# A change to a kernel

A Trainium2 kernel in raw Bass. Each change is traced through the code before it is run; then its result is given, and at the end why.

## The inputs

The reference program's inputs, by name, type and shape:

~~~text
x: float32 [8, 256, 512]
ctx_2048: float32 [8, 256, 512]
L0_xattn_Wi: float32 [1536, 16]
L0_xattn_bi: float32 [16]
L0_xattn_Wf: float32 [1536, 16]
L0_xattn_bf: float32 [16]
L0_xattn_ln_scale: float32 [512]
L0_ffn_w_gate: float32 [2048, 512]
L0_ffn_w_up: float32 [2048, 512]
L0_ffn_w_down: float32 [512, 2048]
~~~

## The kernel

This version passes the check below. Parts that the changes do not touch are left out, as marked.

~~~python
import concourse.bass as bass
from concourse import mybir
from contextlib import ExitStack
F32 = mybir.dt.float32
BF16 = mybir.dt.bfloat16
I32 = mybir.dt.int32
FP8 = mybir.dt.float8e4
ALU = mybir.AluOpType
ACT = mybir.ActivationFunctionType
AX = mybir.AxisListType
P = 128
B, S, E = 8, 256, 512
NH, DH = 16, 32
HC = E // P
HPC = P // DH
NCH = S // P
INNER = 2048
IC = INNER // P
TILES = B * NCH
MXB = 32
VW = DH + 1
SPLIT = 3
DROW = 32
DCN = 6
GK = 2 * NH
UN = 1024
UB = UN // MXB
XB = NCH * E // MXB
LN_EPS = 1e-5
EPS = 1e-6
NEG = -1e30
D_MAX = 1e18
EXPO = 0x7F800000
W_UNIT = 2.0 ** -4
INV_W = float(252 << 23)
W_SLOPE = 2.0 ** 22 * 0.8125
W_BASE = 2.0 ** 23 * 0.5625 * W_UNIT
W_LOW = -6.0 * W_UNIT
W_HIGH = (2.0 ** 23 * 2.1875 + 6.0) * W_UNIT
INV_A = float((254 - 4) << 23)
ACT_MAX = 7.5 * 2.0 ** -6
W_OUT = 1.0 / (4.0 * W_UNIT)
A_OUT = 16.0
PW = 1024
PC = PW // E
PK = PW // P
PB = PW // MXB
DVE_PRE, DVE_LINKS, FFN_LINKS, POOL_PRE, POOL_LINKS = 4, 17, 6, 2, 6
class Stage:
    def __init__(self, sem, per):
        self.sem, self.per = sem, per
    def at(self, step, k):
        return step * self.per + k + 1
    def two_back(self, step, k):
        first = isinstance(step, int) and step == 0
        return self.at(step, max(k - 1, 0) if first else k - 1)
    def unit(self, w):
        return self.at(w, 1)
    def unit_before(self, w, n):
        return self.at(0, 0) if isinstance(w, int) and w < n else self.at(w, 1 - n)
class Chain:
    def __init__(self, eng, sem, per):
        self.eng, self.sem, self.per = eng, sem, per
        self.base = self.k = self.before = 0
    def link(self, ins):
        self.tag(ins)
        self.wait()
    def tag(self, ins):
        self.k += 1
        ins.then_inc(self.sem, 1)
    def wait(self):
        self.eng.wait_ge(self.sem, self.base + self.k)
    def enter(self, rounds):
        if self.k:
            self.before, self.k = self.k, 0
        self.base = rounds * self.per + self.before
    def again(self):
        assert self.k == self.per, self.k
        self.k = 0
    def leave(self, rounds):
        self.base, self.k = self.before + rounds * self.per, 0
def kernel_body(nc, x, ctx_in, wi, bi, wf, bf, ln_scale, w_gate, w_up, w_down,
# ... lines 83 to 87 left out
    wu_v = w_up.rearrange("(b t p) h -> b p t h", p=P, t=2)
    wd_v = w_down.rearrange("(t p) (b k) -> b p t k", p=P, k=S)
    wi_v = wi.rearrange("(c p) n -> p c n", p=P)
    wf_v = wf.rearrange("(c p) n -> p c n", p=P)
    stages = []
    with ExitStack() as st:
        def sb(name, shape, dt=F32):
            return st.enter_context(nc.sbuf_tensor(name, shape, dt))
        def sem(name):
            return st.enter_context(nc.semaphore(name))
        def stage(name, per=1):
            stages.append(Stage(sem(name), per))
            return stages[-1]
        x1_dram = nc.dram_tensor("x1_scratch", [TILES, P, E], F32, kind="Internal").ap()
        gs_dram = nc.dram_tensor("gate_split_scratch", [2 * SPLIT, P, S], BF16, kind="Internal").ap()
        g5_dram = nc.dram_tensor("gate_carry_scratch", [P, P], F32, kind="Internal").ap()
# ... lines 104 to 106 left out
        hot = sb("hot", [P, HC], BF16)
        brow = sb("brow", [1, GK])
        cen = sb("cen", [P, P])
        lns = sb("lns", [P, E])
        mhalf = sb("mhalf", [P, NCH])
        wbase = sb("wbase", [P, 1])
# ... lines 113 to 118 left out
        def early_part(i):
            return early[:, i * NCH * E:(i + 1) * NCH * E].rearrange("p (c e) -> p c e", c=NCH)
# ... lines 121 to 138 left out
        Sst = [sb(f"Sst{p}", [P, HC, VW]) for p in range(2)]
        vp = [sb(f"vp{p}", [P, NCH, NH, VW]) for p in range(2)]
        vw = sb("vw", [P, NH, VW])
        DC = [sb(f"DC{n}", [P, HC * P]) for n in range(DCN)]
        hf = [sb(f"hf{p}", [P, NCH, NH, VW]) for p in range(2)]
        wgt = vw[:, :, :].rearrange("p h d -> p (h d)")[:, 0:3 * HC * GK].rearrange("p (c k) -> p c k", k=GK)
        ones = qs[0][:, 0:NCH, :].rearrange("p a t -> p (a t)")
        gn = qs[1][:, :, :].rearrange("p (a c) t -> p a c t", a=2)
# ... lines 147 to 150 left out
        fc, nms, e2, wj, g5 = mn, ab, ig, f2, ab[:, 0:P]
        spl = hf[0][:, :, :, :].rearrange("p c h d -> p (c h d)")[:, 0:SPLIT * S].bitcast(BF16) \
            .rearrange("p (s t) -> p s t", t=S)
        sm = sb("sm", [P, 5, NCH, NH])
        st2 = sb("st2", [P, NCH, 6])
        mv2 = sb("mv2", [P, NCH, 2])
# ... lines 157 to 176 left out
        def spent(i):
            return kTa[:, i, :, :].rearrange("p a b -> p (a b)")
# ... lines 179 to 189 left out
        psA = st.enter_context(nc.psum_tensor("psA", [P, HPC, 512], F32))
        psB = [st.enter_context(nc.psum_tensor(f"psB{i}", [P, 512], F32)) for i in range(2)]
        psC = [st.enter_context(nc.psum_tensor(f"psC{i}", [P, 512], F32)) for i in range(2)]
        const_ld = sem("const_ld")
        pool_init = sem("pool_init")
        dve_init = sem("dve_init")
# ... lines 196 to 202 left out
        dve_ffn_step = sem("dve_ffn_step")
        pool_pre_step = sem("pool_pre_step")
        pool_step = sem("pool_step")
        act_gate_step = sem("act_gate_step")
        act_step = sem("act_step")
        x_ld = [sem(f"x_ld{p}") for p in range(2)]
        c_ld = [sem(f"c_ld{p}") for p in range(2)]
        st_ready = stage("st_ready")
        mv_ready = stage("mv_ready")
        rs_ready = stage("rs_ready")
        qn_ready = stage("qn_ready")
        tr_done = stage("tr_done", 2)
        tr_ev = stage("tr_ev", 2)
        gate_mm = sem("gate_mm")
        gn_ready = sem("gn_ready")
        gtr_mm = sem("gtr_mm")
        ls_ready = sem("ls_ready")
        decay_ready = sem("decay_ready")
        split_ready = sem("split_ready")
        gexp_ready = sem("gexp_ready")
        g5_ready = sem("g5_ready")
        gT_mm = sem("gT_mm")
        gT_ev = sem("gT_ev")
        gs_st = sem("gs_st")
        g5_st = sem("g5_st")
        w_ld = [sem(f"w_ld{p}") for p in range(2)]
        y_ready = stage("y_ready")
        pow_ready = stage("pow_ready")
        m_ready = stage("m_ready")
        wn_ready = stage("wn_ready")
        wq_ready = stage("wq_ready")
        wT_mm = stage("wT_mm")
        wT_ev = stage("wT_ev")
        d_ld = sem("d_ld")
        g5b_ld = sem("g5b_ld")
        ctc_ld = sem("ctc_ld")
        xr_ld = sem("xr_ld")
        v_mm = stage("v_mm", 2)
        vp_ready = stage("vp_ready", 2)
        vw_ready = stage("vw_ready")
        qs_ready = stage("qs_ready")
        state_mm = stage("state_mm")
        state_ev = stage("state_ev")
        qk_done = stage("qk_done", 8)
        d_mm = stage("d_mm", 8)
        d_exp = stage("d_exp", 8)
        c_ready = stage("c_ready", 8)
        h_done = stage("h_done", 8)
        inter_done = stage("inter_done")
        h_ev = stage("h_ev", 2)
        sq_ready = stage("sq_ready")
        hv_ready = stage("hv_ready")
        he_ready = stage("he_ready")
        hr_ready = stage("hr_ready")
        hn_ready = stage("hn_ready")
        x1_ready = stage("x1_ready")
        x1_st = sem("x1_st")
        mv2_ready = stage("mv2_ready")
        rs2_ready = stage("rs2_ready")
        xn_ready = stage("xn_ready")
        xc_ready = stage("xc_ready")
        xq_ready = stage("xq_ready")
        xqT_mm = stage("xqT_mm")
        xqT_ev = stage("xqT_ev")
        gate_done = stage("gate_done", 2)
        up_done = stage("up_done", 2)
        silu_done = stage("silu_done", 2)
# ... lines 270 to 281 left out
        def blocks(ap):
            return ap.rearrange("p (a b) -> p a b", b=MXB)
        def spread(ap, n, width=MXB):
            return ap.unsqueeze(2).broadcast_to([P, n, width])
        def settle(eng):
            eng.sem_inc(waits_carried, 1)
        def pipeline(chain, eng, step):
            step(0, 0, 0, True, False)
            with eng.Fori(0, B // 2 - 1) as i:
                for q in range(2):
                    if chain and q == 0:
                        chain.enter(i)
                    step(2 * i + q + 1, 1 - q, i + q, False, False)
                if chain:
                    chain.again()
            if chain:
                chain.leave(B // 2 - 1)
            step(B - 1, 1, B // 2 - 1, False, True)
        def pipeline2(chain, eng, step):
            step(0, 0, 0, True, False)
            step(1, 1, 0, False, False)
            with eng.Fori(0, B // 2 - 2) as i:
                for q in range(2):
                    if chain and q == 0:
                        chain.enter(i)
                    step(2 * i + q + 2, q, i + 1, False, False)
                if chain:
                    chain.again()
            if chain:
                chain.leave(B // 2 - 2)
            step(B - 2, 0, B // 2 - 1, False, False)
            step(B - 1, 1, B // 2 - 1, False, True)
        def after(p, n):
            return 1 - p, n + p
        @block.sync
        def _(sp):
            for s in stages:
                sp.sem_inc(s.sem, 1)
            sp.sem_inc(x1_st, 16)
            for s in out_st:
                sp.sem_inc(s, 16)
            def load_x(b, p):
                sp.dma_start(xt[p], x_v[b]).then_inc(x_ld[p], 16)
            def load_c(b, p):
                sp.dma_start(ct[p], ctx_v[b]).then_inc(c_ld[p], 16)
            def load_w(src, p, parts):
                dst = wraw[p][:, :].rearrange("p (t h) -> p t h", t=parts)
                sp.dma_start(dst, src).then_inc(w_ld[p], 16)
            load_x(0, 0)
            load_c(0, 0)
            load_w(wd_v[0], 0, HC)
            for k in range(2):
                sp.dma_start(wgt[:, :, NH * k:NH * (k + 1)], (wi_v, wf_v)[k]).then_inc(const_ld, 16)
                sp.dma_start(brow[0:1, NH * k:NH * (k + 1)],
                             (bi, bf)[k].rearrange("(a n) -> a n", a=1)).then_inc(const_ld, 16)
            load_x(1, 1)
            load_c(1, 1)
            load_w(wd_v[1], 1, HC)
            sp.dma_start(lns[:, :], ln_scale.rearrange("(a n) -> a n", a=1).broadcast_to([P, E])).then_inc(const_ld, 16)
            def pre_turn(b, p, n):
                sp.wait_ge(tr_done.sem, tr_done.at(b, 1))
                settle(sp)
                load_x(b + 2, p)
                sp.wait_ge(tr_done.sem, tr_done.at(b, 2))
                settle(sp)
                load_c(b + 2, p)
                sp.wait_ge(y_ready.sem, y_ready.unit(b))
                settle(sp)
                load_w(wd_v[b + 2], p, HC)
            with sp.Fori(0, B // 2 - 1) as i:
                for q in range(2):
                    pre_turn(2 * i + q, q, i)
            def load_gate(b):
                load_w(wg_v[b], 0, 2)
            def load_up(b):
                load_w(wu_v[b], 1, 2)
            def load_ctc(b):
                sp.dma_start(ctc[:, :], ctx_v[b][:, 0, :]).then_inc(ctc_ld, 16)
            def load_xr(b):
                sp.dma_start(xr, x_v[b]).then_inc(xr_ld, 16)
            def load_decay(b, p):
                rows = bass.ts(b, NH)
                for c in range(NCH):
                    r = DROW * (2 * p + c)
                    t = slice(c * P, (c + 1) * P)
                    sp.dma_start(movt[r:r + SPLIT, :, :].rearrange("s j (i t) -> s (j i) t", t=P),
                                 gs_dram[0:SPLIT, rows, t]).then_inc(d_ld, 16)
                    for s in range(SPLIT):
                        k = r + SPLIT + HC * s
                        sp.dma_start(statt[k:k + HC, :, :],
                                     gs_dram[SPLIT + s, rows, t].rearrange("(j i) t -> i j t", i=HC)).then_inc(d_ld, 16)
            def load_carry(b):
                for j in range(HPC):
                    src = g5_dram[bass.ts(HPC * b + j, HC), :].rearrange("i t -> (i t)").unsqueeze(0)
                    sp.dma_start(g5b[DH * j:DH * (j + 1), :, :].rearrange("p i t -> p (i t)"),
                                 src.broadcast_to([DH, HC * P])).then_inc(g5b_ld, 16)
            sp.wait_ge(y_ready.sem, y_ready.unit(B - 2))
            load_gate(0)
            sp.wait_ge(y_ready.sem, y_ready.unit(B - 1))
            load_up(0)
            load_ctc(0)
            sp.wait_ge(y_ready.sem, y_ready.unit(B))
            load_gate(1)
            sp.wait_ge(split_ready, 1)
            sp.dma_start(gs_dram.rearrange("s p t -> p s t"), spl[:, :, :]).then_inc(gs_st, 16)
            sp.wait_ge(g5_ready, 1)
            sp.dma_start(g5_dram, g5).then_inc(g5_st, 16)
            sp.wait_ge(dve_init, 1)
            sp.wait_ge(tables_ready, 2)
            sp.wait_ge(gs_st, 16)
            sp.wait_ge(g5_st, 16)
            load_decay(0, 0)
            load_carry(0)
            sp.wait_ge(y_ready.sem, y_ready.unit(B + 1))
            load_up(1)
            sp.wait_ge(tr_done.sem, tr_done.at(B - 1, 2))
            load_xr(0)
            def store_x1(b):
                sp.wait_ge(x1_ready.sem, x1_ready.at(b, 1))
                settle(sp)
                sp.dma_start(x1_dram[bass.ts(b, NCH)].rearrange("c p e -> p c e"), x1).then_inc(x1_st, 16)
            def turn(b, p, first, weights):
                sp.wait_ge(d_mm.sem, d_mm.at(b, 1))
                settle(sp)
# ... lines 406 to 434 left out
            def load_x1(t, p):
                sp.dma_start(x1r[p], x1_dram[t]).then_inc(x1_ld[p], 16)
# ... lines 437 to 450 left out
        def _(gp):
# ... lines 452 to 459 left out
            def rsqrt(chain, dst, src, tmp, mean, negmean, bias):
                settle(gp)
                nc.gpsimd.tensor_scalar(negmean, mean, -1.0, 0.0, ALU.mult, ALU.add)
                chain.link(nc.gpsimd.tensor_scalar(tmp, src, 1.0, LN_EPS, ALU.mult, ALU.add))
                chain.link(nc.gpsimd.tensor_tensor(dst, tmp, mhalf[:, 0:NCH], ALU.pow))
                return nc.gpsimd.tensor_tensor(bias, negmean, dst, ALU.mult)
            def w_back(w, p):
                gp.wait_ge(wn_ready.sem, wn_ready.unit(w))
                settle(gp)
                nc.gpsimd.tensor_tensor(blocks(wq[p][:, :]), blocks(wq[p][:, :]), spread(ws4[p][:, :], UB),
                                        ALU.mult).then_inc(wq_ready.sem, 1)
            def x_rsqrt(b):
                gp.wait_ge(mv_ready.sem, mv_ready.at(b, 1))
                gp.wait_ge(qn_ready.sem, qn_ready.at(b, 0))
                rsqrt(ch, rs1[:, :], mv[:, :, 1], rt1[:, :], mv[:, :, 0], nm1[:, :],
                      nb1[:, :]).then_inc(rs_ready.sem, 1)
            def tables():
                gp.wait_ge(dve_init, 1)
                nc.gpsimd.affine_select(out=mask[:, :], in_=mask[:, :], compare_op=ALU.is_ge, fill=NEG,
                                        base=0, pattern=[[1, P]],
                                        channel_multiplier=-1).then_inc(tables_ready, 1)
                done = 0
                for slot in range(2 * NCH):
                    for s in range(SPLIT):
                        if done:
                            gp.wait_ge(hot_step, done)
                        nc.gpsimd.affine_select(out=hot[:, :], in_=hot[:, :], compare_op=ALU.not_equal, fill=1.0,
                                                base=-(DROW * slot + SPLIT + HC * s), pattern=[[-1, HC]],
                                                channel_multiplier=1).then_inc(hot_step, 1)
                        done += 1
                nc.gpsimd.tensor_tensor(cen[:, :], cen[:, :], ident[:, :], ALU.add).then_inc(pool_init, 1)
            def gate_weights():
                gp.wait_ge(const_ld, 16 * 5)
                nc.gpsimd.tensor_tensor(wgt[:, HC:2 * HC, :], wgt[:, HC:2 * HC, :], wgt[:, 2 * HC:3 * HC, :],
                                        ALU.add).then_inc(wgt_ready, 1)
            def pre_step(b, p, n, first, last):
                if not last:
                    x_rsqrt(b + 1)
                if not first:
                    w_back(b - 1, 1 - p)
            x_rsqrt(0)
            tables()
            gate_weights()
            pipeline(ch, gp, pre_step)
            ch = Chain(gp, pool_step, 2 * POOL_LINKS)
            def head_rsqrt(b):
                var, guess, half, root = (sm[:, k] for k in (3, 4, 2, 0))
                gp.wait_ge(he_ready.sem, he_ready.at(b, 1))
                ch.link(nc.gpsimd.tensor_tensor(half, guess, guess, ALU.mult))
                ch.link(nc.gpsimd.tensor_tensor(half, half, var, ALU.mult))
                settle(gp)
                ch.link(nc.gpsimd.tensor_scalar(half, half, -0.5, 1.5, ALU.mult, ALU.add))
                nc.gpsimd.tensor_tensor(root, guess, half, ALU.mult).then_inc(hr_ready.sem, 1)
            def residual(b):
                hn = sq.rearrange("p c h d -> p c (h d)")
                gp.wait_ge(hn_ready.sem, hn_ready.at(b, 1))
                ch.link(nc.gpsimd.tensor_tensor(hn, hn, lns[:, :].unsqueeze(1).broadcast_to([P, NCH, E]), ALU.mult))
                gp.wait_ge(xr_ld, 16 * b + 16)
                gp.wait_ge(x1_st, 16 * b + 16)
                gp.wait_ge(xn_ready.sem, xn_ready.at(b, 0))
                settle(gp)
                nc.gpsimd.tensor_tensor(x1, hn, xr, ALU.add).then_inc(x1_ready.sem, 1)
            def x1_rsqrt(b):
                gp.wait_ge(mv2_ready.sem, mv2_ready.at(b, 1))
                gp.wait_ge(xn_ready.sem, xn_ready.at(b, 0))
                rsqrt(ch, rs2[:, :], mv2[:, :, 1], rt2[:, :], mv2[:, :, 0], nm2[:, :],
                      nb2[:, :]).then_inc(rs2_ready.sem, 1)
            def weigh(b, p):
                gp.wait_ge(gT_ev, 1)
                gp.wait_ge(vp_ready.sem, vp_ready.at(b, 1))
                gp.wait_ge(state_mm.sem, state_mm.at(b, 0))
                settle(gp)
                nc.gpsimd.tensor_tensor(vw[:, :, :].rearrange("p (i j) d -> p i j d", j=HPC),
                                        vp[p][:, 0, :, :].rearrange("p (i j) d -> p i j d", j=HPC),
                                        gT[:, NCH, bass.ts(b, NH)].rearrange("p (j i) -> p i j", i=HC).unsqueeze(3)
                                        .broadcast_to([P, HC, HPC, VW]), ALU.mult).then_inc(vw_ready.sem, 1)
            def carry_q(b, p):
                gp.wait_ge(g5b_ld, 16 * HPC * b + 16 * HPC)
                if not (isinstance(b, int) and b < 2):
                    gp.wait_ge(inter_done.sem, inter_done.at(b, -1))
                settle(gp)
                nc.gpsimd.tensor_tensor(qs[p][:, :, :], qTa[:, b, :, P:S], g5b[:, :, :], ALU.mult).then_inc(qs_ready.sem, 1)
            def back_x(b):
                gp.wait_ge(xc_ready.sem, xc_ready.at(b, 1))
                settle(gp)
                nc.gpsimd.tensor_tensor(blocks(xd[:, :]), blocks(xc[:, :]), spread(xs4[:, :], XB),
                                        ALU.mult).then_inc(xq_ready.sem, 1)
# ... lines 547 to 562 left out
            weigh(0, 0)
            w_back(B, 0)
            carry_q(0, 0)
            pipeline(ch, gp, step)
            def back_p(t, h):
                gp.wait_ge(q_ready.sem, q_ready.at(t, h + 1))
                gp.wait_ge(pT_mm.sem, pT_mm.two_back(t, h))
                settle(gp)
                nc.gpsimd.tensor_tensor(blocks(pd[h]), blocks(pc[h]),
                                        spread(ps4[h][:, :], PB), ALU.mult).then_inc(pq_ready.sem, 1)
            def add_x1(t, p, n):
                gp.wait_ge(x1_ld[p], 16 * n + 16)
                gp.wait_ge(out_st[p], 16 * n + 16)
                gp.wait_ge(y_ev.sem, y_ev.at(t, 1))
                settle(gp)
                nc.gpsimd.tensor_tensor(yo[p], x1r[p], ya[p], ALU.add).then_inc(y_out.sem, 1)
            head_rsqrt(B - 1)
            residual(B - 1)
            x1_rsqrt(B - 1)
            for h in range(2):
                back_p(0, h)
            back_x(B - 1)
            for h in range(2):
                back_p(1, h)
            add_x1(0, 0, 0)
            with gp.Fori(0, TILES // 2 - 1) as i:
                for p in range(2):
                    for h in range(2):
                        back_p(2 * i + 2 + p, h)
                    add_x1(2 * i + 1 + p, 1 - p, i + p)
            add_x1(TILES - 1, 1, TILES // 2 - 1)
        @block.scalar
        def _(act):
            act.preload_act_table_set("natural_log_exp_and_others")
            def x_norm(b, p):
                act.wait_ge(rs_ready.sem, rs_ready.at(b, 1))
                for c in range(NCH):
                    last = nc.scalar.activation(xt[p][:, c, :], xt[p][:, c, :], ACT.Identity, scale=rs1[:, c:c + 1],
                                                bias=nb1[:, c:c + 1])
                last.then_inc(qn_ready.sem, 1)
            def copy_T(b, k):
                act.wait_ge(tr_done.sem, tr_done.at(b, k + 1))
                for c in range(NCH):
                    last = nc.scalar.activation((qTa, kTa)[k][:, b, :, c * P:(c + 1) * P],
                                                psA[:, 2 * k + c, :].rearrange("p (i t) -> p i t", i=HC), ACT.Copy)
                last.then_inc(tr_ev.sem, 1)
            def round_const(w, p):
                act.wait_ge(pow_ready.sem, pow_ready.unit(w))
                nc.scalar.activation(wm[:, :], wm[:, :], ACT.Identity, scale=W_SLOPE,
                                     bias=wbase[:, 0:1]).then_inc(m_ready.sem, 1)
            def evac_gate_up(w, which, b):
                act.wait_ge(wT_mm.sem, wT_mm.unit(w))
                nc.scalar.activation((WgT, WuT)[which][:, :, bass.ts(b, 2 * P)],
                                     psC[1][:, :].bitcast(BF16).rearrange("p (c t) -> p c t", c=HC),
                                     ACT.Copy).then_inc(wT_ev.sem, 1)
            def evac_down(w, b):
                act.wait_ge(wT_mm.sem, wT_mm.unit(w))
                nc.scalar.activation(WdT[:, bass.ts(b, 2), :].rearrange("p a b -> p (a b)"), psC[1][:, :].bitcast(BF16),
                                     ACT.Copy).then_inc(wT_ev.sem, 1)
            def pre_step(b, p, n, first, last):
                if not last:
                    x_norm(b + 1, 1 - p)
                copy_T(b, 0)
                copy_T(b, 1)
                round_const(b, p)
                if not first:
                    evac_down(b - 1, b - 1)
# ... lines 630 to 648 left out
            def copy_v(b, p, c):
                act.wait_ge(v_mm.sem, v_mm.at(b, c + 1))
                if c == 0:
                    act.wait_ge(h_done.sem, h_done.at(b - 1, 0) if not isinstance(b, int) or b else h_done.at(0, 0))
                nc.scalar.activation(vp[p][:, c, :, 0:DH], psC[0][:, :].rearrange("p (h d) -> p h d", d=DH),
                                     ACT.Copy).then_inc(vp_ready.sem, 1)
# ... lines 655 to 666 left out
            def head_power(b):
                act.wait_ge(hv_ready.sem, hv_ready.at(b, 1))
                ch.link(nc.scalar.activation(sm[:, 4], sm[:, 3], ACT.Ln))
                nc.scalar.activation(sm[:, 4], sm[:, 4], ACT.Exp, scale=-0.5).then_inc(he_ready.sem, 1)
            def copy_state(b, p):
                if not (isinstance(b, int) and b < 2):
                    act.wait_ge(inter_done.sem, inter_done.at(b, -1))
                act.wait_ge(state_mm.sem, state_mm.at(b, 1))
                nc.scalar.activation(Sst[p][:, :, :].rearrange("p i d -> p (i d)"), psC[0][:, 0:HC * VW],
                                     ACT.Copy, scale=float(DH) ** -0.5).then_inc(state_ev.sem, 1)
            def exps(b, n):
                act.wait_ge(d_mm.sem, d_mm.at(b, n + 1))
                nc.scalar.activation(DC[n % DCN][:, :], psB[n % 2][:, :], ACT.Exp).then_inc(d_exp.sem, 1)
            def copy_h(b, p, c):
                if c == 0 and not (isinstance(b, int) and b < 2):
                    act.wait_ge(hn_ready.sem, hn_ready.at(b, -1))
                if c == 0:
                    act.wait_ge(h_done.sem, h_done.at(b, HPC))
                else:
                    act.wait_ge(inter_done.sem, inter_done.at(b, 1))
                nc.scalar.activation(hf[p][:, c, :, :].rearrange("p (i j) d -> p j i d", j=HPC),
                                     psA[:, :, 0:HC * VW].rearrange("p j (i d) -> p j i d", d=VW),
                                     ACT.Copy).then_inc(h_ev.sem, 1)
            def square(b, p):
                act.wait_ge(h_ev.sem, h_ev.at(b, 2))
                act.wait_ge(x1_ready.sem, x1_ready.at(b, 0))
                nc.scalar.activation(sq, hf[p][:, :, :, 0:DH], ACT.Square).then_inc(sq_ready.sem, 1)
            def x1_norm(b):
                act.wait_ge(rs2_ready.sem, rs2_ready.at(b, 1))
                act.wait_ge(xc_ready.sem, xc_ready.at(b, 0))
                for c in range(NCH):
                    last = nc.scalar.activation(xn[:, c, :], x1[:, c, :], ACT.Identity, scale=rs2[:, c:c + 1],
                                                bias=nb2[:, c:c + 1])
                last.then_inc(xn_ready.sem, 1)
            def evac_xq(b):
                act.wait_ge(xqT_mm.sem, xqT_mm.at(b, 1))
                nc.scalar.activation(spent_b[:, b, 0:NCH * E], psC[1][:, :].bitcast(BF16), ACT.Copy).then_inc(xqT_ev.sem, 1)
# ... lines 704 to 736 left out
            def silu(t, h):
                act.wait_ge(p_ready.sem, p_ready.at(t, h))
                act.wait_ge(gate_done.sem, gate_done.at(t, h + 1))
                nc.scalar.activation(sg, psA[:, 0:PC, :].rearrange("p a b -> p (a b)"), ACT.Silu,
                                     scale=W_OUT * A_OUT).then_inc(silu_done.sem, 1)
            def pT_copy(t, h):
                act.wait_ge(down_done.sem, down_done.two_back(t, h))
                act.wait_ge(pT_mm.sem, pT_mm.at(t, h + 1))
                nc.scalar.activation(pTs[h], psB[h][:, :].bitcast(BF16), ACT.Copy).then_inc(pT_ev.sem, 1)
            def y_copy(t, p):
                act.wait_ge(down_done.sem, down_done.at(t, 2))
                act.wait_ge(y_out.sem, y_out.at(t, 0))
                nc.scalar.activation(ya[p], psC[p][:, :], ACT.Copy,
                                     scale=(W_OUT * A_OUT) ** 2).then_inc(y_ev.sem, 1)
            def tile(t, p):
                for h in range(2):
                    pT_copy(t - 1, h)
                    silu(t, h)
                y_copy(t - 1, p)
# ... lines 756 to 769 left out
        def _(ve):
# ... lines 771 to 779 left out
            for slot in range(2 * NCH):
                nc.vector.memset(statt[DROW * slot:DROW * slot + SPLIT, :, :], 1.0)
            for p in range(2):
                last = nc.vector.memset(vp[p][:, :, :, DH:VW], 1.0)
            last.then_inc(dve_init, 1)
            ch = Chain(ve, dve_pre_step, 2 * DVE_PRE)
            def reduce_blocks(src, am):
                return nc.vector.tensor_reduce(am, src, AX.X, ALU.max, apply_absolute_value=True)
            def power(am, s4):
                return nc.vector.tensor_scalar(s4.bitcast(I32), am.bitcast(I32), EXPO, None, ALU.bitwise_and)
            def inverse(s4, inv, magic):
                return nc.vector.tensor_scalar(inv.bitcast(I32), s4.bitcast(I32), -1.0, magic, ALU.mult, ALU.add)
            def w_front(w, p, n):
                ve.wait_ge(w_ld[p], 16 * n + 16)
                ch.link(reduce_blocks(blocks(wraw[p][:, :]), wam[p][:, :]))
                ve.wait_ge(wq_ready.sem, wq_ready.unit_before(w, 2))
                ch.link(power(wam[p][:, :], ws4[p][:, :]))
                ch.link(inverse(ws4[p][:, :], winv[p][:, :], INV_W))
                nc.vector.tensor_tensor(blocks(wy[p][:, :]), blocks(wraw[p][:, :]), spread(winv[p][:, :], UB),
                                        ALU.mult).then_inc(y_ready.sem, 1)
            def w_pow(w, p):
                ve.wait_ge(y_ready.sem, y_ready.unit(w))
                ve.wait_ge(wn_ready.sem, wn_ready.unit_before(w, 1))
                nc.vector.tensor_scalar(wm[:, :].bitcast(I32), wy[p][:, :].bitcast(I32), EXPO, None,
                                        ALU.bitwise_and).then_inc(pow_ready.sem, 1)
            def w_round(w, p):
                ve.wait_ge(m_ready.sem, m_ready.unit(w))
                ch.link(nc.vector.scalar_tensor_tensor(out=wy[p][:, :], in0=wy[p][:, :], scalar=W_LOW, in1=wm[:, :],
                                                       op0=ALU.max, op1=ALU.add))
                ve.wait_ge(wT_mm.sem, wT_mm.unit_before(w, 2))
                nc.vector.scalar_tensor_tensor(out=wq[p][:, :], in0=wy[p][:, :], scalar=W_HIGH, in1=wm[:, :],
                                               op0=ALU.min, op1=ALU.subtract).then_inc(wn_ready.sem, 1)
            def x_stats(b, p, n):
                ve.wait_ge(x_ld[p], 16 * n + 16)
                ve.wait_ge(mv_ready.sem, mv_ready.at(b, 0))
                for c in range(NCH):
                    last = nc.vector.bn_stats(stt[:, c, :], xt[p][:, c, :])
                last.then_inc(st_ready.sem, 1)
                ve.wait_ge(st_ready.sem, st_ready.at(b, 1))
                ve.wait_ge(rs_ready.sem, rs_ready.at(b, 0))
                settle(ve)
                for c in range(NCH):
                    last = nc.vector.bn_aggr(mv[:, c, :], stt[:, c, :])
                last.then_inc(mv_ready.sem, 1)
            def pre_step(b, p, n, first, last):
                if not last:
                    x_stats(b + 1, *after(p, n))
                w_front(b, p, n)
                if not first:
                    w_round(b - 1, 1 - p)
                w_pow(b, p)
            x_stats(0, 0, 0)
            pipeline(ch, ve, pre_step)
            ch = Chain(ve, dve_gate_step, 0)
            ch.k = 2
            w_front(B, 0, B // 2)
            w_round(B - 1, 1)
            w_pow(B, 0)
            w_front(B + 1, 1, B // 2)
            ve.wait_ge(hot_step, 2 * NCH * SPLIT)
            nc.vector.tensor_copy(movt[:, :, :].rearrange("p j (i t) -> p j i t", t=P),
                                  hot[:, :].unsqueeze(1).unsqueeze(3).broadcast_to([P, HPC, HC, P])).then_inc(tables_ready, 1)
            ve.wait_ge(ls_ready, 1)
            ch.link(nc.vector.scalar_tensor_tensor(out=f2[:, :], in0=mn[:, :], scalar=-1.0, in1=ab[:, :],
                                                   op0=ALU.mult, op1=ALU.subtract))
            ch.link(nc.vector.tensor_tensor_scan(fc, ones, f2, 0.0, ALU.mult, ALU.add))
            ch.link(nc.vector.tensor_tensor(ga, ig, fc, ALU.subtract))
            ch.link(nc.vector.tensor_tensor_scan(gmx, ga, ga, -3e38, ALU.max, ALU.max))
            nc.vector.tensor_scalar(spl[:, 0, :], gmx, -1.0, None, ALU.mult)
            ch.link(nc.vector.tensor_scalar(ng, gmx, -1.0, None, ALU.mult))
            nc.vector.tensor_tensor(nms, ng, fc, ALU.subtract).then_inc(decay_ready, 1)
            ch.tag(nc.vector.tensor_copy(spl[:, SPLIT, :], ga))
            ch.link(nc.vector.tensor_tensor(f2, ng, spl[:, 0, :], ALU.subtract))
            ch.tag(nc.vector.tensor_tensor(fc, ga, spl[:, SPLIT, :], ALU.subtract))
            ch.link(nc.vector.tensor_copy(spl[:, 1, :], f2))
            ch.tag(nc.vector.tensor_copy(spl[:, SPLIT + 1, :], fc))
            nc.vector.tensor_tensor(spl[:, 2, :], f2, spl[:, 1, :], ALU.subtract)
            ch.wait()
            nc.vector.tensor_tensor(spl[:, SPLIT + 2, :], fc, spl[:, SPLIT + 1, :],
                                    ALU.subtract).then_inc(split_ready, 1)
            w_round(B, 0)
            w_pow(B + 1, 1)
            ch = Chain(ve, dve_step, 2 * DVE_LINKS)
            def c_mult(b, n):
                ve.wait_ge(qk_done.sem, qk_done.at(b, n + 1))
                ve.wait_ge(d_exp.sem, d_exp.at(b, n + 1))
                nc.vector.scalar_tensor_tensor(out=DC[n % DCN][:, :], in0=psA[:, n % HPC, :], scalar=float(DH) ** -0.5,
                                               in1=DC[n % DCN][:, :], op0=ALU.mult, op1=ALU.mult).then_inc(c_ready.sem, 1)
            def head_var(b, p):
# ... lines 869 to 872 left out
                ch.wait()
                low = gT[:, 0:NCH, bass.ts(b, NH)].rearrange("p c (j i) -> p c i j", i=HC)
                ch.link(nc.vector.tensor_tensor(sm[:, 1].rearrange("p c (i j) -> p c i j", j=HPC),
                                                sm[:, 0].rearrange("p c (i j) -> p c i j", j=HPC), low, ALU.max))
# ... lines 877 to 882 left out
            def head_norm(b, p):
                ve.wait_ge(hr_ready.sem, hr_ready.at(b, 1))
                nc.vector.tensor_tensor(sq.rearrange("p c h d -> p (c h) d"),
                                        hf[p][:, :, :, 0:DH].rearrange("p c h d -> p (c h) d"),
                                        spread(sm[:, 0].rearrange("p c h -> p (c h)"), NCH * NH),
                                        ALU.mult).then_inc(hn_ready.sem, 1)
            def x1_stats(b):
                ve.wait_ge(x1_ready.sem, x1_ready.at(b, 1))
                for c in range(NCH):
                    last = nc.vector.bn_stats(st2[:, c, :], x1[:, c, :])
                ch.link(last)
                settle(ve)
                for c in range(NCH):
                    last = nc.vector.bn_aggr(mv2[:, c, :], st2[:, c, :])
                last.then_inc(mv2_ready.sem, 1)
# ... lines 898 to 911 left out
            def step(b, p, n, first, last):
# ... lines 913 to 916 left out
                if not last:
                    w_front(2 * b + B + 2, 0, b + B // 2 + 1)
                w_round(2 * b + B + 1, 1)
                if not first:
# ... lines 921 to 927 left out
                if not last:
                    w_front(2 * b + B + 3, 1, b + B // 2 + 1)
                    w_round(2 * b + B + 2, 0)
                if not first:
# ... lines 932 to 969 left out
        def _(pe):
            pe.wait_ge(pool_init, 3)
            gate_out = psC[0][:, :].rearrange("p (b c k) -> p b c k", b=B, c=NCH)
            def transpose_q(b, p, first):
                pe.wait_ge(qn_ready.sem, qn_ready.at(b, 1))
                if not first:
                    pe.wait_ge(tr_ev.sem, tr_ev.at(b, -1))
                for c in range(NCH):
                    for i4 in range(HC):
                        last = nc.tensor.transpose(psA[:, c, i4 * P:(i4 + 1) * P], xt[p][:, c, i4 * P:(i4 + 1) * P],
                                                   ident[:, :])
                last.then_inc(tr_done.sem, 1)
            def transpose_k(b, p, n, first):
                pe.wait_ge(c_ld[p], 16 * n + 16)
                if not first:
                    pe.wait_ge(tr_ev.sem, tr_ev.at(b, 0))
                for c in range(NCH):
                    for i4 in range(HC):
                        last = nc.tensor.transpose(psA[:, NCH + c, i4 * P:(i4 + 1) * P],
                                                   ct[p][:, c, i4 * P:(i4 + 1) * P], ident[:, :])
                last.then_inc(tr_done.sem, 1)
            def gate_bias():
                pe.wait_ge(dve_init, 1)
                pe.wait_ge(const_ld, 16 * 5)
                pe.wait_ge(wgt_ready, 1)
                nc.tensor.matmul(psC[0][:, :].rearrange("p (a k) -> p a k", k=GK), ones[0:1, 0:P],
                                 brow[0:1, :].unsqueeze(1).broadcast_to([1, B * NCH, GK]), start=True, stop=False,
                                 skip_group_check=True)
            def gates(b):
                pe.wait_ge(tr_ev.sem, tr_ev.at(b, 2))
                settle(pe)
                for c in range(NCH):
                    for k in range(2 * HC):
                        src = (qTa if k < HC else kTa)[:, b, k % HC, c * P:(c + 1) * P]
                        last = nc.tensor.matmul(gate_out[:, b, c, :], src, wgt[:, k, :], start=False,
                                                stop=k == 2 * HC - 1, skip_group_check=True)
                return last
            def w_transpose(w, p, order):
                pe.wait_ge(wT_ev.sem, wT_ev.unit_before(w, 1))
                pe.wait_ge(wq_ready.sem, wq_ready.unit(w))
                dst = psC[1][:, :].bitcast(BF16)
                for s, d in order:
                    last = nc.tensor.transpose(dst[:, d * P:(d + 1) * P], wq[p][:, s * P:(s + 1) * P], identb[:, :])
                last.then_inc(wT_mm.sem, 1)
            rows_order = [(t * HC + c, c * 2 + t) for c in range(HC) for t in range(2)]
            cols_order = [(t * 2 + k, k * HC + t) for k in range(2) for t in range(HC)]
            def pre_step(b, p, n, first, last):
                transpose_q(b, p, first)
                transpose_k(b, p, n, first)
                if first:
                    gate_bias()
                else:
                    gates(b - 1)
                    w_transpose(b - 1, 1 - p, cols_order)
            for b in range(B):
                pre_step(b, b % 2, b // 2, b == 0, b == B - 1)
            gates(B - 1).then_inc(gate_mm, 1)
            w_transpose(B - 1, 1, cols_order)
            pe.wait_ge(gn_ready, 1)
            for k in range(2):
                for c in range(NCH):
                    last = nc.tensor.transpose(psB[0][:, k * S + c * P:k * S + (c + 1) * P], gn[:, k, c, :], ident[:, :])
            last.then_inc(gtr_mm, 1)
            def centre(b, c):
                if c == 0:
                    pe.wait_ge(state_ev.sem, state_ev.at(b, 0))
                else:
                    pe.wait_ge(vp_ready.sem, vp_ready.at(b, 1))
                settle(pe)
                for i4 in range(HC):
                    last = nc.tensor.matmul(psC[0][:, i4 * P:(i4 + 1) * P], kTa[:, b, i4, c * P:(c + 1) * P], cen[:, :],
                                            start=True, stop=True)
                last.then_inc(v_mm.sem, 1)
            def state(b):
                pe.wait_ge(ctc_ld, 16 * b + 16)
                pe.wait_ge(vp_ready.sem, vp_ready.at(b, 2))
                pe.wait_ge(vw_ready.sem, vw_ready.at(b, 1))
                for h in range(NH):
                    i4, j = divmod(h, HPC)
                    last = nc.tensor.matmul(psC[0][DH * j:DH * (j + 1), i4 * VW:(i4 + 1) * VW],
                                            ctc[:, DH * h:DH * (h + 1)], vw[:, h, :], start=True, stop=True)
                last.then_inc(state_mm.sem, 1)
            def qk(b, c):
                pe.wait_ge(h_ev.sem, h_ev.at(b, c))
                settle(pe)
                for i4 in range(HC):
                    for j in range(HPC):
                        r = slice(DH * j, DH * (j + 1))
                        last = nc.tensor.matmul(psA[:, j, i4 * P:(i4 + 1) * P], kTa[r, b, i4, c * P:(c + 1) * P],
                                                qTa[r, b, i4, c * P:(c + 1) * P], start=True, stop=True)
                        if i4 == HC - 1:
                            last.then_inc(qk_done.sem, 1)
            def decay(b, p, n):
                c, j = divmod(n, HPC)
                if n == 0:
                    pe.wait_ge(d_ld, 16 * NCH * (1 + SPLIT) * b + 16 * NCH * (1 + SPLIT))
                if not (isinstance(b, int) and b == 0 and n < 2):
                    pe.wait_ge(d_exp.sem, d_exp.at(b, n - 1))
                r = slice(DROW * (2 * p + c), DROW * (2 * p + c + 1))
                nc.tensor.matmul(psB[n % 2][:, :].rearrange("p (i t) -> p i t", i=HC), identb[:, :], mask[:, :].unsqueeze(1).broadcast_to([P, HC, P]),
                                 start=True, stop=False, skip_group_check=True)
                nc.tensor.matmul(psB[n % 2][:, :], statt[r, j, :], movt[r, j, :], start=False, stop=True,
                                 skip_group_check=True).then_inc(d_mm.sem, 1)
            def heads(b, p, n):
                c, j = divmod(n, HPC)
                if j == 0:
                    pe.wait_ge(vp_ready.sem, vp_ready.at(b, c + 1))
                pe.wait_ge(c_ready.sem, c_ready.at(b, n + 1))
                for i4 in range(HC):
                    last = nc.tensor.matmul(psA[:, j, i4 * VW:(i4 + 1) * VW], DC[n % DCN][:, i4 * P:(i4 + 1) * P],
                                            vp[p][:, c, HPC * i4 + j, :], start=i4 == 0, stop=c == 0, skip_group_check=True)
                last.then_inc(h_done.sem, 1)
            def inter(b, p):
                pe.wait_ge(state_ev.sem, state_ev.at(b, 1))
                pe.wait_ge(qs_ready.sem, qs_ready.at(b, 1))
                for i4 in range(HC):
                    for j in range(HPC):
                        r = slice(DH * j, DH * (j + 1))
                        last = nc.tensor.matmul(psA[:, j, i4 * VW:(i4 + 1) * VW], qs[p][r, i4, :], Sst[p][r, i4, :],
                                                start=False, stop=True, skip_group_check=True)
                last.then_inc(inter_done.sem, 1)
            def x_transpose(b):
                pe.wait_ge(xq_ready.sem, xq_ready.at(b, 1))
                dst = psC[1][:, :].bitcast(BF16)
                for k in range(NCH * HC):
                    last = nc.tensor.transpose(dst[:, k * P:(k + 1) * P], xd[:, k * P:(k + 1) * P], identb[:, :])
                last.then_inc(xqT_mm.sem, 1)
            def decay_qk(b, p):
                decay(b, p, 0)
                qk(b, 0)
                decay(b, p, 1)
            def step(b, p, n, first, last):
                w_transpose(2 * b + B, 0, rows_order)
                for k in range(HPC):
                    heads(b, p, k)
                decay(b, p, 4)
                decay(b, p, 5)
                centre(b, 1)
                qk(b, 1)
                if b >= 2:
                    pe.wait_ge(wT_ev.sem, wT_ev.unit(2 * b + B))
                    x_transpose(b - 2)
                state(b)
                decay(b, p, 6)
                decay(b, p, 7)
                for k in range(HPC, 2 * HPC):
                    heads(b, p, k)
                inter(b, p)
                if b >= 2:
                    pe.wait_ge(xqT_ev.sem, xqT_ev.at(b - 2, 1))
                w_transpose(2 * b + B + 1, 1, rows_order)
                if not last:
                    decay_qk(b + 1, 1 - p)
                    centre(b + 1, 0)
                    decay(b + 1, 1 - p, 2)
                    decay(b + 1, 1 - p, 3)
            pe.wait_ge(pool_init, 4)
            centre(0, 0)
            pe.wait_ge(gexp_ready, 2)
            for k in range(NCH + 1):
                src = e2[:, k * P:(k + 1) * P] if k < NCH else wj[:, 0:P]
                last = nc.tensor.transpose(psB[1][:, k * P:(k + 1) * P], src, ident[:, :])
            last.then_inc(gT_mm, 1)
            pe.wait_ge(tables_ready, 2)
            pe.wait_ge(ls_ready, 1)
            pe.wait_ge(gT_ev, 1)
            decay_qk(0, 0)
            decay(0, 0, 2)
            decay(0, 0, 3)
            for b in range(B):
                step(b, b % 2, b // 2, b == 0, b == B - 1)
            def gate(t, b, q, h):
                pe.wait_ge(silu_done.sem, silu_done.at(t, h))
                for a in range(PC):
                    for c in range(HC):
                        last = nc.tensor.matmul(psA[:, a, :], xqT[q][:, b, c * P:(c + 1) * P],
                                                WgT[:, c, h * PW + a * E:h * PW + (a + 1) * E],
                                                start=c == 0, stop=c == HC - 1)
                last.then_inc(gate_done.sem, 1)
            def up(t, b, q, h):
                pe.wait_ge(p_ready.sem, p_ready.at(t, h))
                for a in range(PC):
                    for c in range(HC):
                        last = nc.tensor.matmul(psA[:, PC + a, :], xqT[q][:, b, c * P:(c + 1) * P],
                                                WuT[:, c, h * PW + a * E:h * PW + (a + 1) * E],
                                                start=c == 0, stop=c == HC - 1)
                last.then_inc(up_done.sem, 1)
            def p_transpose(t, h):
                pe.wait_ge(pT_ev.sem, pT_ev.two_back(t, h))
                pe.wait_ge(pq_ready.sem, pq_ready.at(t, h + 1))
                dst = psB[h][:, :].bitcast(BF16)
                for k in range(PK):
                    last = nc.tensor.transpose(dst[:, k * P:(k + 1) * P], pd[h][:, k * P:(k + 1) * P], identb[:, :])
                last.then_inc(pT_mm.sem, 1)
            def down(t, p, h):
                if h == 0:
                    pe.wait_ge(y_ev.sem, y_ev.at(t, 0))
                pe.wait_ge(pT_ev.sem, pT_ev.at(t, h + 1))
                for k in range(PK):
                    last = nc.tensor.matmul(psC[p][:, :], pTs[h][:, k * P:(k + 1) * P], WdT[:, PK * h + k, :],
                                            start=h == 0 and k == 0, stop=h == 1 and k == PK - 1)
                last.then_inc(down_done.sem, 1)
            def tile(t, b, q):
                for h in range(2):
                    p_transpose(t - 1, h)
                    gate(t, b, q, h)
                    up(t, b, q, h)
                    down(t - 1, 1 - q, h)
# ... lines 1178 to 1194 left out
_INS = ['x', 'ctx_2048', 'L0_xattn_Wi', 'L0_xattn_bi', 'L0_xattn_Wf', 'L0_xattn_bf', 'L0_xattn_ln_scale',
        'L0_ffn_w_gate', 'L0_ffn_w_up', 'L0_ffn_w_down']
_OUTS = [((8, 256, 512), 'float32')]
def kernel(**inputs):
# ... lines 1199 to 1204 left out
    for name in _INS:
        a = _np.ascontiguousarray(inputs[name])
        arrays[f"in_{name}_dram"] = a
        args.append(nc.dram_tensor(f"in_{name}_dram", a.shape, _mybir.dt.from_np(a.dtype), kind="ExternalInput").ap())
    for i, (shape, dtype) in enumerate(_OUTS):
        dt = _mybir.dt.from_np(_np.dtype(dtype))
        args.append(nc.dram_tensor(f"out_{i}_dram", shape, dt, kind="ExternalOutput").ap())
# ... lines 1212 to 1215 left out
~~~

## The check

Each version is built for the chip and then run in the instruction-level simulator with its race detector on. The run must end, and the outputs must be finite and agree with the reference within bounds. A version can fail by a data race, a semaphore race, a deadlock, NaN or inf, wrong values, a read of memory that it has not written, or a refusal by the build. The simulator fills memory that was never written with NaN and refuses most reads of bytes that still belong to an earlier tile.

## Change 1, to the kernel above

~~~diff
--- before.py
+++ after.py
@@ -233,7 +233,7 @@
         wq_ready = stage("wq_ready")
         wT_mm = stage("wT_mm")
         wT_ev = stage("wT_ev")
-        d_ld = sem("d_ld")
+        d_ld = [sem(f"d_ld{c}") for c in range(NCH)]
         g5b_ld = sem("g5b_ld")
         ctc_ld = sem("ctc_ld")
         xr_ld = sem("xr_ld")
@@ -327,17 +327,10 @@
             def load_w(src, p, parts):
                 dst = wraw[p][:, :].rearrange("p (t h) -> p t h", t=parts)
                 sp.dma_start(dst, src).then_inc(w_ld[p], 16)
-            load_x(0, 0)
-            load_c(0, 0)
-            load_w(wd_v[0], 0, HC)
             for k in range(2):
-                sp.dma_start(wgt[:, :, NH * k:NH * (k + 1)], (wi_v, wf_v)[k]).then_inc(const_ld, 16)
-                sp.dma_start(brow[0:1, NH * k:NH * (k + 1)],
-                             (bi, bf)[k].rearrange("(a n) -> a n", a=1)).then_inc(const_ld, 16)
-            load_x(1, 1)
-            load_c(1, 1)
-            load_w(wd_v[1], 1, HC)
-            sp.dma_start(lns[:, :], ln_scale.rearrange("(a n) -> a n", a=1).broadcast_to([P, E])).then_inc(const_ld, 16)
+                load_x(k, k)
+                load_w(wd_v[k], k, HC)
+                load_c(k, k)
             def pre_turn(b, p, n):
                 sp.wait_ge(tr_done.sem, tr_done.at(b, 1))
                 settle(sp)
@@ -365,11 +358,11 @@
                     r = DROW * (2 * p + c)
                     t = slice(c * P, (c + 1) * P)
                     sp.dma_start(movt[r:r + SPLIT, :, :].rearrange("s j (i t) -> s (j i) t", t=P),
-                                 gs_dram[0:SPLIT, rows, t]).then_inc(d_ld, 16)
+                                 gs_dram[0:SPLIT, rows, t]).then_inc(d_ld[c], 16)
                     for s in range(SPLIT):
                         k = r + SPLIT + HC * s
                         sp.dma_start(statt[k:k + HC, :, :],
-                                     gs_dram[SPLIT + s, rows, t].rearrange("(j i) t -> i j t", i=HC)).then_inc(d_ld, 16)
+                                     gs_dram[SPLIT + s, rows, t].rearrange("(j i) t -> i j t", i=HC)).then_inc(d_ld[c], 16)
             def load_carry(b):
                 for j in range(HPC):
                     src = g5_dram[bass.ts(HPC * b + j, HC), :].rearrange("i t -> (i t)").unsqueeze(0)
@@ -495,11 +488,12 @@
             def pre_step(b, p, n, first, last):
                 if not last:
                     x_rsqrt(b + 1)
+                if first:
+                    tables()
+                    gate_weights()
                 if not first:
                     w_back(b - 1, 1 - p)
             x_rsqrt(0)
-            tables()
-            gate_weights()
             pipeline(ch, gp, pre_step)
             ch = Chain(gp, pool_step, 2 * POOL_LINKS)
             def head_rsqrt(b):
@@ -593,6 +587,11 @@
             add_x1(TILES - 1, 1, TILES // 2 - 1)
         @block.scalar
         def _(act):
+            for k in range(2):
+                act.dma_start(wgt[:, :, NH * k:NH * (k + 1)], (wi_v, wf_v)[k]).then_inc(const_ld, 16)
+                act.dma_start(brow[0:1, NH * k:NH * (k + 1)],
+                              (bi, bf)[k].rearrange("(a n) -> a n", a=1)).then_inc(const_ld, 16)
+            act.dma_start(lns[:, :], ln_scale.rearrange("(a n) -> a n", a=1).broadcast_to([P, E])).then_inc(const_ld, 16)
             act.preload_act_table_set("natural_log_exp_and_others")
             def x_norm(b, p):
                 act.wait_ge(rs_ready.sem, rs_ready.at(b, 1))
@@ -822,10 +821,12 @@
                     last = nc.vector.bn_aggr(mv[:, c, :], stt[:, c, :])
                 last.then_inc(mv_ready.sem, 1)
             def pre_step(b, p, n, first, last):
+                if first:
+                    w_front(b, p, n)
                 if not last:
                     x_stats(b + 1, *after(p, n))
-                w_front(b, p, n)
-                if not first:
+                if not first:
+                    w_front(b, p, n)
                     w_round(b - 1, 1 - p)
                 w_pow(b, p)
             x_stats(0, 0, 0)
@@ -1020,11 +1021,13 @@
                     gate_bias()
                 else:
                     gates(b - 1)
-                    w_transpose(b - 1, 1 - p, cols_order)
+                    if not last:
+                        w_transpose(b - 1, 1 - p, cols_order)
             for b in range(B):
                 pre_step(b, b % 2, b // 2, b == 0, b == B - 1)
             gates(B - 1).then_inc(gate_mm, 1)
-            w_transpose(B - 1, 1, cols_order)
+            for b in (B - 2, B - 1):
+                w_transpose(b, b % 2, cols_order)
             pe.wait_ge(gn_ready, 1)
             for k in range(2):
                 for c in range(NCH):
@@ -1061,8 +1064,8 @@
                             last.then_inc(qk_done.sem, 1)
             def decay(b, p, n):
                 c, j = divmod(n, HPC)
-                if n == 0:
-                    pe.wait_ge(d_ld, 16 * NCH * (1 + SPLIT) * b + 16 * NCH * (1 + SPLIT))
+                if j == 0:
+                    pe.wait_ge(d_ld[c], 16 * (1 + SPLIT) * b + 16 * (1 + SPLIT))
                 if not (isinstance(b, int) and b == 0 and n < 2):
                     pe.wait_ge(d_exp.sem, d_exp.at(b, n - 1))
                 r = slice(DROW * (2 * p + c), DROW * (2 * p + c + 1))
@@ -1130,10 +1133,12 @@
                 src = e2[:, k * P:(k + 1) * P] if k < NCH else wj[:, 0:P]
                 last = nc.tensor.transpose(psB[1][:, k * P:(k + 1) * P], src, ident[:, :])
             last.then_inc(gT_mm, 1)
+            qk(0, 0)
             pe.wait_ge(tables_ready, 2)
             pe.wait_ge(ls_ready, 1)
             pe.wait_ge(gT_ev, 1)
-            decay_qk(0, 0)
+            decay(0, 0, 0)
+            decay(0, 0, 1)
             decay(0, 0, 2)
             decay(0, 0, 3)
             for b in range(B):
~~~

### Trace

1. The hunks in order.
 - `d_ld` becomes two semaphores, `d_ld[0]` and `d_ld[1]`, one per chunk `c`.
 - The sync queue now starts with x, w, c for k = 0 and 1. The five `const_ld` loads (`wgt`, `brow`, `lns`) leave it.
 - `load_decay` increments `d_ld[c]`: four DMAs of 16 each per batch and chunk, into `movt` and `statt`.
 - On Pool, `tables()` and `gate_weights()` move behind `x_rsqrt(1)`.
 - The ACT queue issues the five constant loads before the table preload.
 - On Vector, in the first pre-step only, `w_front(0)` moves ahead of `x_stats(1)`.
 - On PE, `w_transpose(6)` moves behind `gates(7)`. It touches `psC[1]`, `wT_mm` and `wT_ev`.
 - `decay` waits on `d_ld[c]` when `j == 0`, for `64*b + 64`.
 - `qk(0, 0)` moves ahead of the waits on `tables_ready`, `ls_ready` and `gT_ev`, writing all four `psA` banks.

2. Constant loads on ACT. Five DMAs of 16 give 80, and the printed readers wait `16 * 5`: Pool in `gate_weights` and PE in `gate_bias`. `lns` is first read in `residual` on Pool, behind that same wait of 80. The destinations are SBUF, there is no cast and no transpose, so a DMA issued from ACT is legal. The initial writers are the DMAs themselves, under the same names. The total of 80 needs every one of the five, so their completion order is irrelevant.

3. Sync order. `w_ld[0]`, `x_ld[0]` and `c_ld[0]` each get exactly one DMA before their first reader, and the same holds for index 1. The next loads sit behind `tr_done` and `y_ready` in `pre_turn`. Each of these semaphores has at most one DMA not yet waited for.

4. Could the Pool move form a cycle? `x_rsqrt(1)` waits `mv_ready >= 3` and `qn_ready >= 2`.
 - The first comes from `x_stats(1)` on Vector, which needs `x_ld[1] >= 16`, `mv_ready >= 2` and `rs_ready >= 2`. `x_rsqrt(0)` supplies the last.
 - The second comes from `x_norm(0)` on ACT, which needs `rs_ready >= 2`.
 - Neither needs `tables_ready`, `wgt_ready` or the fourth `pool_init`.
 - PE starts on `pool_init >= 3`, supplied elsewhere (the Pool head is left out), and meets `wgt_ready` only in `gate_bias`.
 The Pool chain still has k = 2 and then 4, because `tables` and `gate_weights` use their own semaphores. There is no cycle.

5. Vector reorder. `w_front(0)` waits `w_ld[0] >= 16` and `wq_ready >= 1`, the latter supplied by the sync start. It makes three links, and `x_stats` makes none, so the chain values do not move.
 - Trip b = 0: `w_front(0)`, `x_stats(1)`, `w_pow(0)`.
 - Trip b = 3: `x_stats(4)`, `w_front(3)`, `w_round(2)`, `w_pow(3)`, as before.
 - Trip b = 7: `w_front(7)`, `w_round(6)`, `w_pow(7)`.
 Each `w_front` occurs once. `stt` is protected by `mv_ready.at(b, 0)` and `mv` by `rs_ready.at(b, 0)`.

6. Deferred `w_transpose(6)`. Who waits for it before `gates(7)` can run? ACT's step 7 does `copy_T(7, 0)`, `copy_T(7, 1)`, `round_const(7)`, then `evac_down(6)`. `gates(7)` needs `tr_ev.at(7, 2)`, which both copies give before ACT blocks on `wT_mm`. `w_round(7)` waits `wT_mm.unit_before(7, 2)` = 7, reached by `w_transpose(5)`. `w_round(8)` waits 8, reached once 6 has run. The loop `for b in (B - 2, B - 1)` uses p = 0 and 1, matching `wq`. `psC[1]` keeps its hand-over `wT_ev.unit_before(w, 1)`. This closes.

7. Early `qk(0, 0)`. It waits `h_ev.at(0, 0)` = 1, true from the start. Is `psA` free? The last transposes were evacuated by `copy_T(7, *)`, and `gates(7)` on the same PE queue waited `tr_ev.at(7, 2)`. The printed gate-phase transposes use `psB[0]` and `psB[1]`. `qTa[:, 0]` and `kTa[:, 0]` were written by `copy_T(0, *)` long before. The skipped waits concern `mask`, `movt`, `statt` and `psB`, which `qk` does not touch, and `decay(0, 0, 0)` still follows them.

8. The split semaphore. In the old code `decay(b, p, 0)` waited for all eight DMAs of batch b (128b + 128), so `d_mm.at(b, 1)` implied that both chunks had landed. Now `decay(b, p, 0)` waits only `d_ld[0] >= 64b + 64`. `d_ld[1]` is first waited for at n = 4, in `step(b)` after four `heads`. What gates the next batch's loads? `turn(b, p, ...)` opens with `sp.wait_ge(d_mm.sem, d_mm.at(b, 1))` and `settle(sp)`; the rest of `turn` is left out.

9. What can that wait be for? `d_mm.at(b, 1)` = 8b + 2 means that `decay(b, p, 0)` is done, hence on the in-order PE also `decay(b-1, 1-p, 7)`. That last one is the final reader of slot 1 - p of `movt` and `statt`, the slot which `load_decay(b + 1, 1 - p)` overwrites. Those bytes are also needed by `decay(b + 1, 1 - p, 0)` at the end of `step(b)`. So the printed wait fits the start of `load_decay(b + 1, 1 - p)`; its exact place in `turn` is not printed.

10. With that placement, b = 0: `d_ld[1]` receives four DMAs from `load_decay(0, 0)`. PE passes `d_ld[0] >= 64`, runs `decay(0, 0, 0)`, and `d_mm` becomes 2. The sync queue may then issue four more DMAs on `d_ld[1]` for batch 1. PE's wait `d_ld[1] >= 64` at n = 4 is still ahead, and nothing printed confirms the first four. The Trainium skill's DMA page says two DMAs in flight that share a semaphore can fill each other's count, and that completion is not FIFO per issuing engine. For example, 48 from batch 0 plus 16 from batch 1 meets the wait while a `statt` row group is missing. The same happens at b = 3: the wait is 256, with 448 - 256 = 192 irrelevant and the sum of batches 3 and 4 able to reach it.

11. Correction to step 10: the figure 192 has no meaning. For b = 3 the wait is 64·3 + 64 = 256, and the increments of batch 4 can raise the count from below 256 towards 320 before batch 3 has landed. `d_ld[0]` is free of this, since its batch-b wait precedes `d_mm.at(b, 1)`.

12. Weighing. Engine orders, constants, `psA` and the deferred transpose all close. The open fault is the wait on `d_ld[1]`, which increments of two batches can meet because the sync gate still stands on `d_mm.at(b, 1)`, an event that no longer proves chunk 1 arrived. It rests partly on the unseen placement in `turn`. In simulator timing the data would probably be right, so the detector's semaphore finding should come before any wrong value. The forecast is a semaphore race.

Verdict before the run: it fails with a semaphore race (chance of passing: 27 in 100).

### Result

The version failed with a semaphore race.

~~~text
SemaphoreRace: PE (I-3175) waits for semaphore $147 d_ld1 >= 64, which can be met by SP (I-192) (incremented it to 16), SP (I-193) (incremented it to 32), SP (I-194) (incremented it to 48), SP (I-195) (incremented it to 64) and also by SP (I-210) (incremented it to 80), SP (I-211) (incremented it to 96), SP (I-212) (incremented it to 112), SP (I-213) (incremented it to 128): on hardware the wait may pass after either.
~~~

## Trying a fix

Steps 8 and 10 found this fault: PE's wait `d_ld1 >= 64`, at n = 4 of batch 0, may count SP's I-192 to I-195 or I-210 to I-213, likely batch 1's. A repair must keep those four increments off batch 0's semaphore; indexing it by slot and chunk keeps the split.

~~~diff
--- before.py
+++ after.py
@@ -234,5 +234,5 @@
         wT_mm = stage("wT_mm")
         wT_ev = stage("wT_ev")
-        d_ld = [sem(f"d_ld{c}") for c in range(NCH)]
+        d_ld = [sem(f"d_ld{k}") for k in range(2 * NCH)]
         g5b_ld = sem("g5b_ld")
         ctc_ld = sem("ctc_ld")
@@ -359,9 +359,9 @@
                     t = slice(c * P, (c + 1) * P)
                     sp.dma_start(movt[r:r + SPLIT, :, :].rearrange("s j (i t) -> s (j i) t", t=P),
-                                 gs_dram[0:SPLIT, rows, t]).then_inc(d_ld[c], 16)
+                                 gs_dram[0:SPLIT, rows, t]).then_inc(d_ld[NCH * p + c], 16)
                     for s in range(SPLIT):
                         k = r + SPLIT + HC * s
                         sp.dma_start(statt[k:k + HC, :, :],
-                                     gs_dram[SPLIT + s, rows, t].rearrange("(j i) t -> i j t", i=HC)).then_inc(d_ld[c], 16)
+                                     gs_dram[SPLIT + s, rows, t].rearrange("(j i) t -> i j t", i=HC)).then_inc(d_ld[NCH * p + c], 16)
             def load_carry(b):
                 for j in range(HPC):
@@ -1066,5 +1066,5 @@
                 c, j = divmod(n, HPC)
                 if j == 0:
-                    pe.wait_ge(d_ld[c], 16 * (1 + SPLIT) * b + 16 * (1 + SPLIT))
+                    pe.wait_ge(d_ld[NCH * p + c], 16 * (1 + SPLIT) * (b // 2) + 16 * (1 + SPLIT))
                 if not (isinstance(b, int) and b == 0 and n < 2):
                     pe.wait_ge(d_exp.sem, d_exp.at(b, n - 1))
~~~

Batches b and b + 1 now use different semaphores. Batch b + 2 returns to batch b's, likely behind `d_mm.at(b + 1, 1)`, which PE gives after its wait at n = 4 of batch b. Counts are 64, 128, 192, 256 per semaphore, with `b` a Python integer on PE. Two more semaphores must fit, and the left-out calls must pass the slot that matches the batch. A hidden second fault remains possible, but the other reorders traced cleanly. Chance of passing: 80 in 100.

The patched version passed the check.

The run confirms that the four semaphores build and that the split waits pass the check; the patched version was not run on a chip. The patch cures the fault and gives up two semaphores but no overlap. The cause's "must keep those four increments off batch 0's semaphore" is too strong: holding batch 1's chunk-1 loads until `decay(0, 0, 4)` would also order them. That they are batch 1's, and the release of batch b + 2, are guesses at left-out lines of `turn`.

## Why change 1 failed

The rule is the check's, and the message applies it: a wait that increments of two different groups of DMAs can meet is refused, unless the later ones are ordered after the wait or after the increments that it counts. Before the change, `decay` at n = 0 waited for all eight DMAs of its batch, so `d_mm.at(b, 1)` covered both chunks.

The Trainium skill's DMA page reports stale data on trn2 when two DMAs in flight share a semaphore, so the fault can also show on a chip: PE could read unfinished `movt` or `statt` rows (not run).

The trace in hindsight. The forecast was right. Steps 8 to 10 decided it. The "448 - 256 = 192" of step 10 is false: batch 4 carries the count only to 64·5 = 320. Step 11 withdraws it and gives 320.

Steps 9 and 10 rested on the place of `load_decay` in `turn`, partly left out. The message bears that reading out, since a second group of four increments can meet the wait. It names only `d_ld1`, which agrees with step 11 on `d_ld[0]`. The closed items, such as the early `qk(0, 0)` and the deferred `w_transpose(6)`, stand unchanged in the patched version, which passed. The trace named no second fault.

To carry over. When one DMA semaphore is split by chunk and a chunk's wait moves later, check that the event which releases the next batch's loads still comes after every chunk's wait, or at least after the loads which that wait counts have landed, or that those loads use another semaphore.
